# A change to a kernel

A Trainium2 kernel in raw Bass. Each change is traced through the code before it is run; then its result is given, and at the end why.

## The inputs

The reference program's inputs, by name, type and shape:

~~~text
x: float32 [8, 256, 512]
ctx_2048: float32 [8, 256, 512]
mask_BxS2_bk0: bool [8, 256]
L0_attn_q_weight: float32 [512, 512]
L0_attn_k_weight: float32 [512, 512]
L0_attn_v_weight: float32 [512, 512]
L0_attn_o_weight: float32 [512, 512]
L0_attn_q_bias: float32 [512]
L0_attn_k_bias: float32 [512]
L0_attn_v_bias: float32 [512]
L0_attn_o_bias: float32 [512]
L0_ffn_Wg: float32 [1408, 512]
L0_ffn_Wu: float32 [1408, 512]
L0_ffn_Wd: float32 [512, 1408]
L0_ffn_Wr: float32 [8, 512]
L0_ffn_Ag: float32 [8, 16, 512]
L0_ffn_Bg: float32 [8, 1408, 16]
L0_ffn_Au: float32 [8, 16, 512]
L0_ffn_Bu: float32 [8, 1408, 16]
L0_ffn_Ad: float32 [8, 16, 1408]
L0_ffn_Bd: float32 [8, 512, 16]
L1_attn_Wq: float32 [512, 512]
L1_attn_bq: float32 [512]
L1_attn_Wk: float32 [512, 512]
L1_attn_bk: float32 [512]
L1_attn_Wv: float32 [512, 512]
L1_attn_bv: float32 [512]
L1_attn_Wo: float32 [512, 512]
L1_attn_bo: float32 [512]
L1_xattn_ssm_kernel: float32 [32, 512]
L1_xattn_D: float32 [32]
L1_ffn_w1: float32 [2048, 512]
L1_ffn_b1: float32 [2048]
L1_ffn_ln_g: float32 [2048]
L1_ffn_ln_b: float32 [2048]
L1_ffn_w2: float32 [512, 2048]
L1_ffn_b2: float32 [512]
~~~

## The kernel

This version passes the check below. Parts that the changes do not touch are left out, as marked.

~~~python
from contextlib import ExitStack
import numpy as np
import concourse.bass as bass
from concourse import mybir
F32 = mybir.dt.float32
F32R = mybir.dt.float32r
BF16 = mybir.dt.bfloat16
ALU = mybir.AluOpType
ACT = mybir.ActivationFunctionType
AX = mybir.AxisListType
P = 128
B, T, D = 8, 256, 512
N = B * T
KT = D // P
CHUNK = 64
NC = N // CHUNK
# ... lines 17 to 22 left out
GROUPS1, HD1 = 8, 64
DFF, FT = 1408, 11
E_, R_ = 8, 16
INNER, IT = 2048, 16
SH, SD = 32, 8
TB = T // P
class Chain:
    def __init__(self, engine, sem, i=None, per=0):
        self.engine, self.sem, self.i, self.per, self.n = engine, sem, i, per, 0
    def step(self, instruction):
        instruction.then_inc(self.sem, 1)
        self.n += 1
        self.engine.wait_ge(self.sem, self.n if self.i is None else self.i * self.per + self.n)
    def close(self):
        assert self.i is None or self.n == self.per, (self.n, self.per)
class Maker:
    def __init__(self, nc, ctx):
        self.nc, self.ctx = nc, ctx
    def sb(self, name, shape, dt=F32, side="left"):
        return self.ctx.enter_context(self.nc.sbuf_tensor(name, shape, dt, side=side))
    def at(self, offset, name, shape, dt=F32):
        return self.nc.alloc_sbuf_tensor_at(name, shape, dt, offset=offset)
    def ps(self, name, shape, dt=F32):
        return self.ctx.enter_context(self.nc.psum_tensor(name, shape, dt))
# ... lines 47 to 57 left out
        mk = Maker(nc, ctx)
# ... lines 59 to 67 left out
        ones = mk.sb("a0_ones", [NC, P])
# ... lines 69 to 88 left out
        s_ = {n: sem(f"a0_{n}") for n in names}
# ... lines 90 to 311 left out
def attention0_core(nc, io, sem, keep):
    HALF = HEADS0 // 2
    SLOTS = HALF // 2
    NS = 2 * B
    RING = 3
# ... lines 317 to 322 left out
    ring_at, turn_at = {}, {}
# ... lines 324 to 345 left out
        mk = Maker(nc, ctx)
# ... lines 347 to 350 left out
        qs = [mk.sb(f"a1_qs{n}", [P, 2 * SLOTS, T], F32R) for n in range(2)]
        ks, vv = keep["ks"], keep["vv"]
        prob = mk.sb("a1_prob", [P, 4, 2, TB, T])
        rowmax = mk.sb("a1_rowmax", [P, 2, TB, HALF])
        negmax = mk.sb("a1_negmax", [HALF, 2, T], F32R)
        av = mk.sb("a1_av", [P, 2, HEADS0 // 4, T])
        rinv = mk.sb("a1_rinv", [P, 2, HALF])
        ctxt = mk.sb("a1_ctxt", [P, D])
        ring = [mk.ps(f"a1_ring{n}", [P, 512]) for n in range(RING)]
        sT = [mk.ps(f"a1_sT{n}", [P, 2, TB, T]) for n in range(2)]
        pav = mk.ps("a1_pav", [P, 2, T])
        ring_done, ring_read = sem("a1_ring_done"), sem("a1_ring_read")
# ... lines 363 to 365 left out
        sT_done, exp_done, av_done = sem("a1_sT_done"), sem("a1_exp_done"), sem("a1_av_done")
# ... lines 367 to 512 left out
                def claim(n):
                    if n >= RING:
                        pe.wait_ge(ring_read, n - RING + 1)
                    return ring[n % RING]
# ... lines 517 to 632 left out
    dst = staged_piece(raw, n)
# ... lines 634 to 636 left out
        src, dst = io["AuT" if a else "AgT"].rearrange("(k p) e -> p k e", p=P), dst.rearrange("p (k e) -> p k e", e=E_ * R_)
    else:
        src = io["AdT"].rearrange("(f p) e -> p f e", p=P)[:, AD_CUT[c][0]:AD_CUT[c][1], :]
        dst = dst.rearrange("p (f e) -> p f e", e=E_ * R_)
    sp.dma_start(dst, src).then_inc(landed, 16)
def attention0_finish(nc, io, sem, keep):
    NT = N // P
    RING, RR = 4, 8
# ... lines 645 to 647 left out
    rows = (Maker(nc, first).sb("x_first", [P, EARLY * TB, D], side="right"),
            fix.sb("x_rows1", [P, NT - EARLY * TB, D], side="right"))
# ... lines 650 to 654 left out
    with ExitStack() as ctx:
        mk = Maker(nc, ctx)
# ... lines 657 to 675 left out
        ones = mk.sb("a2_ones", [P, P])
# ... lines 677 to 690 left out
        s_ = {n: sem(f"a2_{n}") for n in names}
# ... lines 692 to 699 left out
        with nc.Block() as block:
# ... lines 701 to 760 left out
                dve.tensor_scalar(pdiag[:, :], keep["ident"][0:NC, 0:NC], peak[:, :], None, ALU.mult).then_inc(s_["pdiag_ready"], 1)
# ... lines 762 to 785 left out
                ch.step(dve.tensor_tensor(tdiag[:, :], tinv[0:NC, :], keep["ident"][0:NC, 0:NC], ALU.mult))
# ... lines 787 to 828 left out
            def _(act):
# ... lines 830 to 851 left out
                for i in range(B + 2):
                    if i + 2 < B:
                        rounded(i + 2)
                    for q in range(TB):
                        n = (i - 2) * TB + q
                        if 0 <= n < NT:
                            act.wait_ge(s_["root_ready"], n + 1)
                            act.activation(row_of(rows, n), row_of(rows, n), ACT.Identity, bias=stats[:, n, 8:9],
                                           scale=stats[:, n, 9:10])
# ... lines 861 to 897 left out
        mk = Maker(nc, ctx)
# ... lines 899 to 912 left out
def constants(nc, ctx):
    mk = Maker(nc, ctx)
    keep = dict(ident=mk.sb("ident", [P, P]), identb=mk.sb("identb", [P, P], BF16),
                neghalf=mk.sb("neghalf", [P, 1]))
    made = ctx.enter_context(nc.semaphore("identity_made"))
# ... lines 918 to 934 left out
def cross_attention(nc, io, sem, keep):
    NT = N // P
    HALF = HALF_FF
    rows, ct, cf, mask8, raw = (keep["rows1"][n] for n in ("rows", "ct", "cf", "mask8", "raw"))
# ... lines 939 to 955 left out
    with keep["rows1"]["held"], ExitStack() as ctx:
        mk = Maker(nc, ctx)
# ... lines 958 to 966 left out
        prob = gap[:, 2 * KT * P:2 * KT * P + 2 * T].rearrange("p (u t) -> p u t", u=2)
        probT = gap[:, 2 * KT * P + 2 * T:2 * KT * P + 4 * T].rearrange("p (u b t) -> p u b t", u=2, b=TB)
# ... lines 969 to 978 left out
        s_ = {n: sem(f"c_{n}") for n in names}
# ... lines 980 to 989 left out
        with nc.Block() as block:
# ... lines 991 to 1064 left out
            def _(act):
                for s in range(NT + 6):
# ... lines 1067 to 1074 left out
                    if 0 <= n < NT:
# ... lines 1076 to 1078 left out
                        act.activation(prob[:, n % 2, :], score[:, n % 2, :], ACT.Exp, bias=negmax[:, n:n + 1],
                                       accum_out=rowsum[:, n:n + 1]).then_inc(s_["exp_done"], 1)
# ... lines 1081 to 1147 left out
def attention1_front(mk, start):
    big = KT * D * 4
    return dict(w=[mk.at(start + h * 4 * big, f"d_w{h}", [P, 4, KT, D], F32R) for h in range(2)],
                high=mk.at(start + 8 * big, "d_high", [P, 2, 2, KT, T], F32R),
                xh=mk.at(start + 10 * big, "d_xh", [P, KT, T], F32R),
                xl=mk.at(start + 10 * big + big // 2, "d_xl", [P, KT, T], F32R),
                staging=[mk.at(start + (11 + n) * big, f"d_staging{n}", [P, KT, D]) for n in range(2)])
def expert_feedforward(nc, io, sem, keep):
    ER = E_ * R_
    SCALING = 2.0
    NS = B * FT
# ... lines 1159 to 1164 left out
    for step in range(-1, B + 1):
# ... lines 1166 to 1175 left out
    with own["rows"], own["held"], ExitStack() as ctx:
        mk = Maker(nc, ctx)
# ... lines 1178 to 1187 left out
        pick = mk.sb("f_pick", [P, 2, T])
        weigh = mk.sb("f_weigh", [P, 2, 2, T])
# ... lines 1190 to 1210 left out
        s_ = {n: sem(f"f_{n}") for n in names}
# ... lines 1212 to 1217 left out
        with nc.Block() as block:
# ... lines 1219 to 1263 left out
            def _(pe):
                def claim(item, b):
                    n = MISC[item, b]
                    if n >= 1:
                        pe.wait_ge(s_["misc_read"], n)
# ... lines 1269 to 1329 left out
                def down(t):
# ... lines 1331 to 1341 left out
                    if n < NS:
# ... lines 1343 to 1346 left out
                        for q in range(TB):
                            cols = slice(q * P, (q + 1) * P)
# ... lines 1349 to 1352 left out
                def turn_next(q):
# ... lines 1354 to 1356 left out
                    dst = gu[(NS - 3 + q) % 3][:, :, :].rearrange("p w t -> p (w t)")
# ... lines 1358 to 1369 left out
                for t in range(1, NS + 3):
                    b, s = t // FT, t % FT
                    ahead, tail = b + 1 < B, 1 <= b <= B
# ... lines 1373 to 1398 left out
            def _(act):
# ... lines 1400 to 1416 left out
                def fetch_masks(b, q):
# ... lines 1418 to 1420 left out
                    cols = slice(q * P, (q + 1) * P)
# ... lines 1422 to 1465 left out
                for t in range(NS + 3):
                    b, s = t // FT, t % FT
                    ahead, tail = b + 1 < B, 1 <= b < B
# ... lines 1469 to 1510 left out
            def _(dve):
# ... lines 1512 to 1555 left out
                def low_product(b):
                    dve.wait_ge(s_["a_done"], b + 1)
                    dve.wait_ge(s_["masks_ready"], (b + 1) * 2 * TB)
                    for j in range(2):
                        dve.tensor_tensor(raw_low[:, j, :, :], misc[:, :].rearrange("p (w t) -> p w t", w=2),
                                          pick[:, j, :].unsqueeze(1).broadcast_to([P, 2, T]), ALU.mult).then_inc(s_["low_ready"], 1)
# ... lines 1562 to 1580 left out
                def expand_low(e):
                    dve.wait_ge(s_["bg_high"], e + 1)
                    dve.tensor_tensor(bg[:, e % BR, 1, :, :], entry[:, e % 2, 0:2 * P].rearrange("p (w c) -> p w c", w=2),
                                      bg[:, e % BR, 0, :, :], ALU.subtract).then_inc(s_["bg_ready"], 1)
# ... lines 1585 to 1591 left out
                def take_one(b):
# ... lines 1593 to 1595 left out
                    dve.tensor_tensor(tw[:, 0, :], pt[0][:, 0:T], weigh[:, b % 2, 0, :], ALU.mult).then_inc(s_["one_read"], 1)
                def take_two(b):
                    dve.wait_ge(s_["taken"], (b + 1) * FT + 2)
                    dve.tensor_tensor(tw[:, 1, :], pt[1][:, 0:T], weigh[:, b % 2, 1, :], ALU.mult).then_inc(s_["two_read"], 1)
# ... lines 1600 to 1610 left out
                def normal(b):
                    for q in range(TB):
                        x = xt[:, b % XT, q, :]
                        dve.wait_ge(s_["root_ready"], b * TB + q + 1)
                        dve.tensor_scalar(x, x, stats[:, q, 6:7], stats[:, q, 9:10], ALU.subtract, ALU.mult
                                          ).then_inc(s_["x_ready"], 1)
                    dve.wait_ge(s_["x_ready"], (b + 1) * TB)
# ... lines 1618 to 1629 left out
                for t in range(NS + 3):
                    b, s = t // FT, t % FT
                    ahead, tail = b + 1 < B, b >= 1
# ... lines 1633 to 1655 left out
                    if tail and t < NS and s == 8:
                        normal(b - 1)
# ... lines 1658 to 1661 left out
                    if tail and t < NS and s == 3:
                        take_two(b - 1)
                    if tail and t < NS and s in (5, 6):
# ... lines 1665 to 1668 left out
                for q in range(TB):
                    dve.wait_ge(s_["nx_high"], q + 1)
                    src = gu[(NS - 3 + q) % 3][:, :, :].rearrange("p w t -> p (w t)").rearrange("p (k t) -> p k t", k=KT)
                    dve.tensor_tensor(nxl[:, :, q * P:(q + 1) * P], src, nxh[:, :, q * P:(q + 1) * P], ALU.subtract
                                      ).then_inc(s_["nx_low"], 1)
                for q in range(TB):
                    take_back(B - 1, q)
                normal(B - 1)
STAGES.append(expert_feedforward)
# ... lines 1678 to 1684 stand in the diff
    SUMMED = {(0, 0): 0, (0, 1): 1, (0, 2): 2, (1, 0): 3, (1, 1): 4, (1, 2): 5, (2, 0): 6, (2, 1): 7}
    MEANS_IN, SCALE_IN = 3, 3
    held = ExitStack()
    fix = Maker(nc, held)
    wmean, winv = fix.sb("g_wmean", [P, 2], side="right"), fix.sb("g_winv", [P, 2], side="right")
    front = keep["front1"]
# ... lines 1691 to 1698 stand in the diff
        return step + (0 if item[0] == "o" else 2 if item[0] == "x" else 1)
    ring_at = {}
    for step in STEPS:
        for item in ITEMS:
            if real(owner(step, item)) and (item[0] != "x" or owner(step, item)):
                ring_at[item, owner(step, item)] = len(ring_at)
    with ExitStack() as ctx:
        mk = Maker(nc, ctx)
        mk.sb("d_front", [P, FRONT // 4])
        beta = mk.sb("d_beta", [P, 2, KT])
        vrow = mk.sb("d_vrow", [P, D])
        orow = mk.sb("d_orow", [P, D])
# ... lines 1711 to 1724 stand in the diff
        wq = mk.sb("d_wq", [P, 2, INNER], BF16)
        offset = mk.sb("d_offset", [P, 2])
# ... lines 1727 to 1736 stand in the diff
        got_x = [sem(f"d_got_x{u}") for u in range(XT)]
        got_w = [sem(f"d_got_w{u}") for u in range(2)]
        sent_w = [sem(f"d_sent_w{u}") for u in range(2)]
        stored = sem("d_stored")
        wraw = [piece[:, :, :].rearrange("p k o -> p (k o)") for piece in staging]
        with nc.Block() as block:
            @block.sync
            def _(sp):
# ... lines 1745 to 1747 left out
                def load_piece(m):
                    if m < 2:
                        sp.wait_ge(s_["w_split"], m + 1)
                    elif m < PIECES + 2:
# ... lines 1752 to 1766 left out
                sp.dma_start(beta[:, :, :], io["b1qk"]).then_inc(s_["beta_in"], 16)
                load_x(1)
                sp.dma_start(vrow[:, :], io["b1v"].broadcast_to([P, D])).then_inc(s_["rows_in"], 16)
                sp.dma_start(orow[:, :], io["bo1"].broadcast_to([P, D])).then_inc(s_["rows_in"], 16)
# ... lines 1771 to 1795 left out
            def _(pool):
                pool.wait_ge(s_["rows_in"], 32)
                for step in STEPS:
# ... lines 1799 to 1802 left out
                    if real(b):
                        if b:
                            pool.wait_ge(s_["ring_read"], ring_at["x1", b] + 1)
                        else:
                            pool.wait_ge(got_x[0], 16)
                        for q in range(TB):
                            pool.tensor_tensor(xt[:, b, q, :], xt[:, b, q, :], orow[:, :], ALU.add
                                               ).then_inc(s_["orow_added"], 1)
                    b = step
                    if real(b):
                        for q in range(TB):
                            n = b * TB + q
                            pool.wait_ge(s_["var_ready"], n + 1)
# ... lines 1816 to 1821 left out
            def _(pe):
                def claim(item, b):
                    n = ring_at[item, b]
                    if n >= RING:
                        pe.wait_ge(s_["ring_read"], n - RING + 1)
                    return ring[n % RING]
                def turn_x(b, q):
                    dst = claim(f"x{q}", b)
                    pe.wait_ge(got_x[b % XT], 16 * (b // XT + 1))
                    for k in range(KT):
                        last = pe.transpose(dst[:, k * P:(k + 1) * P], xt[:, b, q, k * P:(k + 1) * P], keep["ident"][:, :])
                    last.then_inc(s_["ring_done"], 1)
                def project(b, wi, half):
                    dst = claim("qk"[wi] + str(half), b)
                    if half == 0 and wi == 0 and b:
                        pe.wait_ge(s_["ring_read"], ring_at["x1", b] + 1)
                    for f in range(2):
                        o, m = half * 2 + f, 0
                        for k in range(KT):
                            for hw, xs in ((0, xh), (1, xh), (0, xl)):
                                last = pe.matmul(dst[:, f * T:(f + 1) * T], w[hw][:, wi, k, o * P:(o + 1) * P], xs[:, k, :],
                                                 start=(m == 0), stop=(m == 3 * KT - 1))
                                m += 1
                    last.then_inc(s_["ring_done"], 1)
                def project_v(b, q):
                    dst, m = claim(f"v{q}", b), 0
                    pe.wait_ge(s_["w_split"], 1)
                    for k in range(KT):
                        for hw, xs in ((0, xh), (1, xh), (0, xl)):
                            last = pe.matmul(dst[:, :], xs[:, k, q * P:(q + 1) * P], w[hw][:, 2, k, :],
                                             start=(m == 0), stop=(m == 3 * KT - 1))
                            m += 1
                    last.then_inc(s_["ring_done"], 1)
# ... lines 1855 to 1900 stand in the diff
                    pe.wait_ge(s_["fl_done"], (b + 1) * PR)
                    pe.wait_ge(s_["w_split"], 2)
                    for k in range(KT):
                        for fs, hw in ((fh, 0), (fh, 1), (fl, 0)):
                            last = pe.matmul(dst[:, :], fs[:, k, q * P:(q + 1) * P], w[hw][:, 3, k, :],
# ... lines 1906 to 1925 stand in the diff
                        project_v(step + 1, 0)
                    if now:
                        values(step, PR - 1)
                    if nxt:
                        project_v(step + 1, 1)
                        scores(step + 1, 0)
                        scores(step + 1, 1)
                    if now:
# ... lines 1934 to 1947 stand in the diff
                    act.activation(w[0][:, n, :, :], staging[n % 2][:, :, :], ACT.Copy).then_inc(s_["w_high"], 1)
                def high_part(b, wi, half):
                    n = ring_at["qk"[wi] + str(half), b]
                    act.wait_ge(s_["ring_done"], n + 1)
                    for f in range(2):
# ... lines 1953 to 1961 stand in the diff
                        act.wait_ge(got_w[c % 2], 16 * (c // 2 + 1))
                        if c >= 2:
                            act.wait_ge(s_["wsum_ready"], c - 1)
                        act.activation(wq[:, c % 2, :], wraw[c % 2], ACT.Abs, accum_out=wsum[:, c:c + 1]
                                       ).then_inc(s_["wsum_ready"], 1)
                def scale_piece(c):
                    act.wait_ge(s_["winv_ready"], 2)
                    act.wait_ge(got_w[c % 2], 16 * (PIECES // 2 + c // 2 + 1))
                    act.activation(wraw[c % 2], wraw[c % 2], ACT.Identity, scale=winv[:, c // KT:c // KT + 1],
                                   bias=offset[:, 0:1]).then_inc(s_["w_scaled"], 1)
                def take_offset(c):
                    act.wait_ge(s_["w_clamped"], c + 1)
                    if c >= 2:
# ... lines 1975 to 1981 stand in the diff
                    if step == -1:
                        act.wait_ge(s_["beta_in"], 16)
                    for pr in range(PR):
                        if nxt:
                            high_part(step + 1, pr // 2, pr % 2)
# ... lines 1987 to 2017 stand in the diff
            @block.vector
            def _(dve):
                def split(n):
                    dve.wait_ge(s_["w_high"], n - 1)
                    dve.tensor_tensor(w[1][:, n, :, :], staging[n % 2][:, :, :], w[0][:, n, :, :], ALU.subtract
                                      ).then_inc(s_["w_split"], 1)
                def low_part(b, wi, half):
                    n = ring_at["qk"[wi] + str(half), b]
                    dve.wait_ge(s_["high_done"], b * 2 * KT + wi * KT + half * 2 + 2)
                    for f in range(2):
                        o = half * 2 + f
# ... lines 2029 to 2050 stand in the diff
                    dve.tensor_tensor(v[:, b % 2, q, :], ring[n % RING][:, :], vrow[:, :], ALU.add).then_inc(s_["ring_read"], 1)
                def residual(b, q):
                    n, x = ring_at[f"o{q}", b], xt[:, b, q, :]
                    dve.wait_ge(s_["ring_done"], n + 1)
                    dve.wait_ge(s_["orow_added"], b * TB + q + 1)
                    dve.tensor_tensor(x, ring[n % RING][:, :], x, ALU.add).then_inc(s_["ring_read"], 1)
                    dve.wait_ge(s_["ring_read"], n + 1)
                    tail.step(dve.bn_stats(stats[:, b, q, 0:6], x))
                    dve.bn_aggr(stats[:, b, q, 6:8], stats[:, b, q, 0:6]).then_inc(s_["var_ready"], 1)
                def normal(b, q):
                    x = xt[:, b, q, :]
                    dve.wait_ge(s_["root_ready"], b * TB + q + 1)
                    dve.tensor_scalar(x, x, stats[:, b, q, 6:7], stats[:, b, q, 1:2], ALU.subtract, ALU.mult
                                      ).then_inc(s_["x_ready"], 1)
                def means():
                    dve.wait_ge(s_["wall_ready"], 1)
                    for n in range(2):
                        mean = wmean[:, n:n + 1]
                        wm.step(dve.tensor_reduce(mean, wall[:, n * KT:(n + 1) * KT], AX.X, ALU.add))
                        wm.step(dve.tensor_scalar(mean, mean, 1.0 / (D * INNER), 1e-5, ALU.mult, ALU.max))
                        dve.reciprocal(winv[:, n:n + 1], mean).then_inc(s_["winv_ready"], 1)
                def clamp(c):
# ... lines 2073 to 2087 stand in the diff
                    if step == -1:
                        dve.wait_ge(s_["beta_in"], 16)
                    if real(step - 1):
                        normal(step - 1, 1)
                    for pr in range(PR):
                        if nxt:
# ... lines 2094 to 2116 stand in the diff
                    if now:
                        feature_low(step, PR - 1)
                    if nxt:
                        maxima(step + 1, 0)
                        maxima(step + 1, 1)
                    if SCALE_IN <= step < SCALE_IN + KT:
                        clamp(2 * (step - SCALE_IN))
                    if now:
# ... lines 2125 to 2145 stand in the diff
    return ap.rearrange("(b h i) f -> h b i f", b=B, i=2 * SD)[n]
def long_convolution(nc, io, sem, keep):
    NT = N // P
    FAR = SD // 2 - 1
    WIDE = SD + SD // 2
    BS = B * SD
    HALF = SD // 2
    COLS = HALF * SD + HALF
    YS = B * COLS
    RING = 4
    CR, QR, ZR = 3, 3, 2
    own_rows = Maker(nc, keep["ternary"]["held"]).sb("x_rows", [P, NT, D])
    keep["ternary"]["rows"] = rows = own_rows
    with ExitStack() as ctx:
        mk = Maker(nc, ctx)
# ... lines 2161 to 2169 left out
        py = [mk.ps(f"e_py{n}", [P, 512]) for n in range(RING)]
        pc = [mk.ps(f"e_pc{n}", [P, 512]) for n in range(2)]
# ... lines 2172 to 2175 left out
        s_ = {n: sem(f"e_{n}") for n in names}
# ... lines 2177 to 2194 left out
        with nc.Block() as block:
# ... lines 2196 to 2249 left out
            def _(act):
                def queries(n):
# ... lines 2252 to 2255 left out
                    dst = qx[:, n % QR, :, :, :, :].rearrange("p k b h w -> p (k b h) w")
                    act.activation(dst[:, :, 0:SD], src, ACT.Copy).then_inc(s_["q_ready"], 1)
                    act.activation(dst[:, :, SD:WIDE], src[:, :, 0:WIDE - SD], ACT.Copy).then_inc(s_["q_ready"], 1)
                def widen(n):
# ... lines 2260 to 2265 left out
                    dst = cx[:, n % CR, :, :, :, :].rearrange("p k b h w -> p (k b) h w")
                    act.activation(dst[:, :, :, 0:SD], src, ACT.Copy).then_inc(s_["c_wide"], 1)
                    act.activation(dst[:, :, :, SD:WIDE], src[:, :, :, 0:WIDE - SD], ACT.Copy).then_inc(s_["c_wide"], 1)
                def put(h):
# ... lines 2270 to 2272 left out
                    act.activation(pc[h % 2][:, 0:KT * BS].rearrange("p (n i) -> p n i", i=SD), every(h, 0, 1, SD)[:, :, 0, :],
                                   ACT.Copy).then_inc(s_["c_ready"], 1)
                def wraps(h):
                    act.wait_ge(s_["z_ready"], (h + 1) * KT)
                    for d in range(1, FAR + 1):
                        plane = planes[:, h % 2, :, HALF + d, :, :]
                        act.activation(plane[:, :, :, 0:d], plane[:, :, :, SD:SD + d], ACT.Copy).then_inc(s_["z_wrapped"], 1)
                def square(n):
                    act.wait_ge(s_["mean_ready"], n + 1)
                    act.activation(junk[:, n % 2, :], rows[:, n, :], ACT.Square, bias=stats[:, n, 1:2],
                                   accum_out=stats[:, n, 2:3]).then_inc(s_["square_ready"], 1)
                def normal(n):
                    act.wait_ge(s_["root_ready"], n + 1)
                    act.activation(rows[:, n, :], rows[:, n, :], ACT.Identity, bias=stats[:, n, 5:6], scale=stats[:, n, 4:5])
# ... lines 2287 to 2347 left out
            def _(dve):
# ... lines 2349 to 2360 left out
                def weigh(h):
                    u, n = h % 2, h // 2
                    if h % 2 == 0:
                        dve.wait_ge(s_["q_ready"], 2 * n + 2)
                    if h >= 2:
                        dve.wait_ge(s_["z_added"], h - 1)
                    for t in range(KT):
                        i = h * KT + t
                        dve.wait_ge(s_["y_done"], i + 1)
                        ys = py[i % RING][:, 0:YS].rearrange("p (b c) -> p b c", c=COLS)
                        y = ys[:, :, 0:HALF * SD].rearrange("p b (d i) -> p b d i", i=SD)
                        dve.tensor_tensor(own(u, t), y, query(t, h, 0, 1, HALF, SD), ALU.mult)
                        dve.tensor_tensor(opposite(u, t), ys[:, :, HALF * SD:COLS].unsqueeze(2).broadcast_to([P, B, 2, HALF]),
                                          query(t, h, HALF, HALF, 2, HALF), ALU.mult)
                        dve.tensor_tensor(moved(u, t), y[:, :, 1:1 + FAR, :], query(t, h, 0, 0, FAR, SD), ALU.mult
                                          ).then_inc(s_["z_ready"], 1)
# ... lines 2377 to 2393 left out
def ternary_feedforward(nc, io, sem, keep):
# ... lines 2395 to 2414 left out
    with own["held"], ExitStack() as ctx:
        mk = Maker(nc, ctx)
# ... lines 2417 to 2424 left out
        shift = mk.sb("g_shift", [P, INNER])
# ... lines 2426 to 2459 left out
        s_ = {n: sem(f"g_{n}") for n in names}
# ... lines 2461 to 2463 left out
        with nc.Block() as block:
# ... lines 2465 to 2513 left out
            def _(act):
# ... lines 2515 to 2524 left out
                for s in STEPS:
# ... lines 2526 to 2542 left out
                    if t is not None:
                        act.wait_ge(s_["mean_ready"], t + 1)
                        act.activation(junk[:, 0, :], ha[:, t % 3, :], ACT.Square, bias=hs[:, t, 1:2],
                                       accum_out=hs[:, t, 2:3]).then_inc(s_["var1"], 1)
                    t = tile_at(s, 0)
                    if t is not None:
# ... lines 2549 to 2551 left out
                        act.activation(q1f[:, t % 2, :, :], pq1[:, :].rearrange("p (k t) -> p k t", k=KT), ACT.Identity,
                                       bias=minus[:, :]).then_inc(s_["turn_read"], 1)
# ... lines 2554 to 2568 left out
            def _(pe):
                def claim(item):
                    n = turn_at[item]
                    if n >= 1:
                        pe.wait_ge(s_["turn_read"], n)
# ... lines 2574 to 2632 left out
            def _(dve):
# ... lines 2634 to 2637 left out
                def group_scales(g):
# ... lines 2639 to 2650 left out
                    high = lhigh[:, of].bitcast(F32)
# ... lines 2652 to 2664 left out
                dve.tensor_tensor(takes[:, 0:1], keep["ident"][0:4, 1:2], keep["ident"][0:4, 3:4], ALU.add).then_inc(s_["consts"], 1)
# ... lines 2666 to 2772 left out
        keep = constants(nc, ctx)
# ... lines 2774 to 2795 left out
~~~

## The check

Each version is built for the chip and then run in the instruction-level simulator with its race detector on. The run must end, and the outputs must be finite and agree with the reference within bounds. A version can fail by a data race, a semaphore race, a deadlock, NaN or inf, wrong values, a read of memory that it has not written, or a refusal by the build. The simulator fills memory that was never written with NaN and refuses most reads of bytes that still belong to an earlier tile. The race detector takes semaphore waits and drains, with what follows from them, as order. Queue order serves between TensorE's matmuls and transposes, except in the row-tile case below; on another engine it does not order a compute instruction's write after an earlier compute instruction's read, whatever the distance. It also counts as data races, when nothing orders them, two engines on one PSUM bank and 32-partition quadrant, reads included; two matmuls from different row tiles of one tiling mode into one bank and quadrant; and two Pool instructions in which different Q7 cores both read or both write the same 16 partitions, the cores being counted from each operand's start partition. A wait on an engine's compute instruction covers its earlier compute instructions. Most reads of SBUF or PSUM bytes last written under another tensor's name are refused, padding included.

## Change 1, to the kernel above

~~~diff
--- before.py
+++ after.py
@@ -1678,7 +1678,8 @@
 def attention1(nc, io, sem, keep):
     G = GROUPS1
     PR = G // 2
-    RING = 4
+    RING = 3
+    SETS = 2
     XT = 4
     STEPS = range(-2, B)
     PIECES = 2 * KT
@@ -1691,8 +1692,7 @@
     w, high, xh, xl, staging = (front[n] for n in ("w", "high", "xh", "xl", "staging"))
     keep["ternary"] = dict(held=held, wmean=wmean, winv=winv)
     SCALE = G ** -0.5
-    ITEMS = ("q0", "q1", "k0", "k1", "v0", "v1", "s00", "s01", "s10", "s11", "o0", "s20", "s21", "s30", "s31", "x0", "x1",
-             "o1", "max")
+    ITEMS = ("q0", "q1", "k0", "k1", "v0", "v1", "o0", "x0", "x1", "o1")
     def real(b):
         return 0 <= b < B
     def owner(step, item):
@@ -1711,14 +1711,12 @@
         xt = mk.sb("d_x", [P, B, TB, D])
         low = mk.sb("d_low", [P, 2, 2, KT, T], F32R)
         v = mk.sb("d_v", [P, 2, TB, D])
-        ones = mk.sb("d_ones", [P, HD1])
-        which = mk.sb("d_which", [P, PR])
-        pick = mk.sb("d_pick", [P, PR, P], F32R)
-        nmax = mk.sb("d_nmax", [P, TB, P])
-        nmaxT = mk.sb("d_nmaxT", [P, T], F32R)
-        prob = mk.sb("d_prob", [P, 4, 2, TB, T])
-        rinv = mk.sb("d_rinv", [P, 2, T])
-        feat = mk.sb("d_feat", [P, PR, T])
+        nmax = mk.sb("d_nmax", [P, PR, 2, TB])
+        shift = mk.sb("d_shift", [P, PR, 2, TB])
+        total = mk.sb("d_total", [P, PR, 2, TB])
+        rinv = mk.sb("d_rinv", [P, PR, 2, TB])
+        prob = mk.sb("d_prob", [P, PR, 2, TB, T])
+        probT = mk.sb("d_probT", [P, 2, 2, TB, T])
         fh = mk.sb("d_fh", [P, PR, T], F32R)
         fl = mk.sb("d_fl", [P, PR, T], F32R)
         stats = mk.sb("d_stats", [P, B, TB, 8])
@@ -1727,10 +1725,11 @@
         wsum = mk.sb("d_wsum", [P, PIECES])
         wall = mk.sb("d_wall", [P, PIECES])
         ring = [mk.ps(f"d_ring{n}", [P, 512]) for n in range(RING)]
-        st = mk.ps("d_st", [P, 2, TB, T])
-        pav = [mk.ps(f"d_pav{n}", [P, 2, T]) for n in range(2)]
-        names = ("rows_in", "beta_in", "w_high", "w_split", "made", "ring_done", "ring_read", "xh_done", "high_done", "sT_done", "exp_done",
-                 "av_done", "av_steps", "feat_done", "fh_done", "fl_done", "orow_added", "tail_steps", "var_ready",
+        square = [[mk.ps(f"d_square{u}{e}", [P, TB, T]) for e in range(2)] for u in range(SETS)]
+        pav = mk.ps("d_pav", [P, 2, T])
+        names = ("rows_in", "beta_in", "w_high", "w_split", "made", "ring_done", "ring_read", "xh_done", "high_done", "scores_done",
+                 "max_done", "shift_done", "exp_done", "rinv_done", "prob_ready", "turned_done", "even_done", "odd_done",
+                 "av_done", "fh_done", "fl_done", "orow_added", "tail_steps", "var_ready",
                  "eps_added", "root_ready", "x_ready", "wsum_ready", "wall_ready", "wmean_steps", "winv_ready", "w_scaled",
                  "w_clamped", "w_ready")
         s_ = {n: sem(f"d_{n}") for n in names}
@@ -1855,46 +1854,48 @@
                 def scores(b, pr):
                     if pr == 0:
                         pe.wait_ge(s_["ring_read"], ring_at["k1", b] + 1)
-                    dst = [claim(f"s{pr}{e}", b) for e in range(2)]
+                    n = b * PR + pr
+                    if pr >= SETS:
+                        pe.wait_ge(s_["exp_done"], 2 * TB * (n - SETS + 1))
+                    elif b:
+                        pe.wait_ge(s_["even_done"], (b - 1) * PR + PR - SETS + pr + 1)
+                        pe.wait_ge(s_["odd_done"], (b - 1) * PR + PR - SETS + pr + 1)
+                    dst = square[pr % SETS]
                     for q in range(TB):
                         cols = slice(q * P, (q + 1) * P)
                         for m, (qs, ks) in enumerate(((high, high), (high, low), (low, high))):
                             for e in range(2):
                                 rows = slice(e * HD1, (e + 1) * HD1)
-                                last = pe.matmul(dst[e][:, q * T:(q + 1) * T], qs[rows, b % 2, 0, pr, cols],
+                                last = pe.matmul(dst[e][:, q, :], qs[rows, b % 2, 0, pr, cols],
                                                  ks[rows, b % 2, 1, pr, :], start=(m == 0), stop=(m == 2))
                                 if q == TB - 1 and m == 2:
-                                    last.then_inc(s_["ring_done"], 1)
-                def turned_scores(b, pr):
-                    if pr == 0:
-                        pe.wait_ge(s_["ring_read"], ring_at["max", b] + 1)
+                                    last.then_inc(s_["scores_done"], 1)
+                def turn_probabilities(b, pr):
                     n = b * PR + pr
-                    if n >= 1:
-                        pe.wait_ge(s_["exp_done"], n)
-                    for t in range(TB):
-                        cols = slice(t * P, (t + 1) * P)
-                        for m, (ks, qs) in enumerate(((high, high), (low, high), (high, low))):
-                            for e in range(2):
-                                rows = slice(e * HD1, (e + 1) * HD1)
-                                pe.matmul(st[:, e, t, :], ks[rows, b % 2, 1, pr, cols], qs[rows, b % 2, 0, pr, :],
-                                          start=(m == 0), stop=False)
-                        for e in range(2):
-                            rows = slice(e * HD1, (e + 1) * HD1)
-                            last = pe.matmul(st[:, e, t, :], pick[rows, pr, :], nmaxT[rows, :], start=False, stop=True)
-                    last.then_inc(s_["sT_done"], 1)
+                    if pr < SETS:
+                        pe.wait_ge(s_["exp_done"], 2 * TB * (b * PR + PR - SETS + pr + 1))
+                    else:
+                        pe.wait_ge(s_["even_done"], n - SETS + 1)
+                        pe.wait_ge(s_["odd_done"], n - SETS + 1)
+                    pe.wait_ge(s_["prob_ready"], n + 1)
+                    for e in range(2):
+                        for t in range(TB):
+                            for q in range(TB):
+                                last = pe.transpose(square[pr % SETS][e][:, t, q * P:(q + 1) * P],
+                                                    prob[:, pr, e, q, t * P:(t + 1) * P], keep["ident"][:, :])
+                        last.then_inc(s_["turned_done"], 1)
                 def values(b, j):
                     n = b * PR + j
-                    pe.wait_ge(s_["exp_done"], n + 1)
+                    pe.wait_ge(s_["even_done"], n + 1)
+                    pe.wait_ge(s_["odd_done"], n + 1)
                     if n >= 2:
-                        pe.wait_ge(s_["feat_done"], n - 1)
+                        pe.wait_ge(s_["fl_done"], n - 1)
                     for t in range(TB):
                         for e in range(2):
                             g = 2 * j + e
-                            pe.matmul(pav[n % 2][e * HD1:(e + 1) * HD1, 0, :], v[:, b % 2, t, g * HD1:(g + 1) * HD1],
-                                      prob[:, n % 4, e, t, :], start=(t == 0), stop=(t == TB - 1), skip_group_check=True)
-                        for e in range(2):
-                            last = pe.matmul(pav[n % 2][e * HD1:(e + 1) * HD1, 1, :], ones[:, :], prob[:, n % 4, e, t, :],
-                                             start=False, stop=(t == TB - 1), skip_group_check=True)
+                            last = pe.matmul(pav[e * HD1:(e + 1) * HD1, n % 2, :], v[:, b % 2, t, g * HD1:(g + 1) * HD1],
+                                             probT[:, n % 2, e, t, :], start=(t == 0), stop=(t == TB - 1),
+                                             skip_group_check=True)
                     last.then_inc(s_["av_done"], 1)
                 def outputs(b, q):
                     dst, m = claim(f"o{q}", b), 0
@@ -1906,20 +1907,14 @@
                                              start=(m == 0), stop=(m == 3 * KT - 1))
                             m += 1
                     last.then_inc(s_["ring_done"], 1)
-                def turn_max(b):
-                    dst = claim("max", b)
-                    pe.wait_ge(s_["ring_read"], ring_at["s31", b] + 1)
-                    for q in range(TB):
-                        last = pe.transpose(dst[:, q * P:(q + 1) * P], nmax[:, q, :], keep["ident"][:, :])
-                    last.then_inc(s_["ring_done"], 1)
-                pe.wait_ge(s_["made"], 6)
+                pe.wait_ge(s_["made"], 2)
                 for step in STEPS:
                     now, nxt, far = real(step), real(step + 1), real(step + 2)
                     for pr in range(PR):
                         if nxt:
                             project(step + 1, pr // 2, pr % 2)
                         if now:
-                            turned_scores(step, pr)
+                            turn_probabilities(step, pr)
                             if pr >= 1:
                                 values(step, pr - 1)
                     if nxt:
@@ -1934,14 +1929,13 @@
                         outputs(step, 0)
                     if nxt:
                         scores(step + 1, 2)
-                        scores(step + 1, 3)
                     if far and step + 2:
                         turn_x(step + 2, 0)
                         turn_x(step + 2, 1)
+                    if nxt:
+                        scores(step + 1, 3)
                     if now:
                         outputs(step, 1)
-                    if nxt:
-                        turn_max(step + 1)
             @block.scalar
             def _(act):
                 def split(n):
@@ -1953,9 +1947,23 @@
                         o = half * 2 + f
                         act.activation(high[:, b % 2, wi, o, :], ring[n % RING][:, f * T:(f + 1) * T], ACT.Identity,
                                        bias=beta[:, wi, o:o + 1]).then_inc(s_["high_done"], 1)
+                def exponentials(b, pr):
+                    n = b * PR + pr
+                    act.wait_ge(s_["shift_done"], n + 1)
+                    for e in range(2):
+                        for q in range(TB):
+                            act.activation(prob[:, pr, e, q, :], square[pr % SETS][e][:, q, :], ACT.Exp, scale=SCALE,
+                                           bias=shift[:, pr, e, q:q + 1], accum_out=total[:, pr, e, q:q + 1]
+                                           ).then_inc(s_["exp_done"], 1)
+                def fetch_even(b, pr):
+                    n = b * PR + pr
+                    act.wait_ge(s_["turned_done"], 2 * n + 1)
+                    act.activation(probT[:, n % 2, 0, :, :], square[pr % SETS][0][:, :, :], ACT.Copy
+                                   ).then_inc(s_["even_done"], 1)
                 def feature_high(b, j):
-                    act.wait_ge(s_["feat_done"], b * PR + j + 1)
-                    act.activation(fh[:, j, :], feat[:, j, :], ACT.Copy).then_inc(s_["fh_done"], 1)
+                    n = b * PR + j
+                    act.wait_ge(s_["av_done"], n + 1)
+                    act.activation(fh[:, j, :], pav[:, n % 2, :], ACT.Copy).then_inc(s_["fh_done"], 1)
                 def magnitudes(step, place):
                     if (step, place) in SUMMED:
                         c = SUMMED[step, place]
@@ -1975,7 +1983,7 @@
                         act.wait_ge(sent_w[c % 2], 16 * (c // 2))
                     act.activation(wq[:, c % 2, :], wraw[c % 2], ACT.Identity, bias=offset[:, 1:2]
                                    ).then_inc(s_["w_ready"], 1)
-                act.wait_ge(s_["made"], 6)
+                act.wait_ge(s_["made"], 2)
                 split(2)
                 for step in STEPS:
                     now, nxt, far = real(step), real(step + 1), real(step + 2)
@@ -1987,31 +1995,30 @@
                         if step == -1 and pr == 3:
                             split(3)
                         if now:
-                            n = step * PR + pr
-                            act.wait_ge(s_["sT_done"], n + 1)
-                            if n >= 4:
-                                act.wait_ge(s_["av_done"], n - 3)
-                            act.activation(prob[:, n % 4, :, :, :], st[:, :, :, :], ACT.Exp, scale=SCALE).then_inc(s_["exp_done"], 1)
+                            fetch_even(step, pr)
                             if pr >= 2:
                                 feature_high(step, pr - 2)
                             if pr == 0 and step > SCALE_IN:
                                 scale_piece(2 * (step - SCALE_IN - 1) + 1)
                             if pr == 1:
                                 magnitudes(step, 0)
+                            if pr == 2 and step > SCALE_IN:
+                                take_offset(2 * (step - SCALE_IN - 1) + 1)
                     if now:
-                        if step > SCALE_IN:
-                            take_offset(2 * (step - SCALE_IN - 1) + 1)
                         feature_high(step, PR - 2)
+                        if SCALE_IN <= step < SCALE_IN + KT:
+                            scale_piece(2 * (step - SCALE_IN))
                         feature_high(step, PR - 1)
                         magnitudes(step, 1)
-                        if SCALE_IN <= step < SCALE_IN + KT:
-                            scale_piece(2 * (step - SCALE_IN))
-                    if far and step + 2:
-                        for q in range(TB):
-                            n = ring_at[f"x{q}", step + 2]
-                            act.wait_ge(s_["ring_done"], n + 1)
-                            act.activation(xh[:, :, q * P:(q + 1) * P], ring[n % RING][:, :].rearrange("p (k t) -> p k t", k=KT),
-                                           ACT.Copy).then_inc(s_["xh_done"], 1)
+                    for pr in range(PR):
+                        if nxt:
+                            exponentials(step + 1, pr)
+                        if far and step + 2 and pr == 1:
+                            for q in range(TB):
+                                n = ring_at[f"x{q}", step + 2]
+                                act.wait_ge(s_["ring_done"], n + 1)
+                                act.activation(xh[:, :, q * P:(q + 1) * P], ring[n % RING][:, :].rearrange("p (k t) -> p k t", k=KT),
+                                               ACT.Copy).then_inc(s_["xh_done"], 1)
                     magnitudes(step, 2)
                     if SCALE_IN <= step < SCALE_IN + KT:
                         take_offset(2 * (step - SCALE_IN))
@@ -2029,22 +2036,33 @@
                         last = dve.scalar_tensor_tensor(low[:, b % 2, wi, o, :], ring[n % RING][:, f * T:(f + 1) * T],
                                                         beta[:, wi, o:o + 1], high[:, b % 2, wi, o, :], ALU.add, ALU.subtract)
                     last.then_inc(s_["ring_read"], 1)
-                def features(b, j):
+                def fetch_odd(b, pr):
+                    n = b * PR + pr
+                    dve.wait_ge(s_["turned_done"], 2 * n + 2)
+                    dve.tensor_copy(probT[:, n % 2, 1, :, :], square[pr % SETS][1][:, :, :]).then_inc(s_["odd_done"], 1)
+                def feature_low(b, j):
                     n = b * PR + j
-                    dve.wait_ge(s_["av_done"], n + 1)
-                    av.step(dve.reciprocal(rinv[:, n % 2, :], pav[n % 2][:, 1, :]))
-                    if n >= PR:
-                        dve.wait_ge(s_["fl_done"], n - PR + 1)
-                    dve.tensor_tensor(feat[:, j, :], pav[n % 2][:, 0, :], rinv[:, n % 2, :], ALU.mult).then_inc(s_["feat_done"], 1)
-                def feature_low(b, j):
-                    dve.wait_ge(s_["fh_done"], b * PR + j + 1)
-                    dve.tensor_tensor(fl[:, j, :], feat[:, j, :], fh[:, j, :], ALU.subtract).then_inc(s_["fl_done"], 1)
+                    dve.wait_ge(s_["fh_done"], n + 1)
+                    dve.tensor_tensor(fl[:, j, :], pav[:, n % 2, :], fh[:, j, :], ALU.subtract).then_inc(s_["fl_done"], 1)
                 def maxima(b, pr):
+                    n = b * PR + pr
                     for e in range(2):
-                        n = ring_at[f"s{pr}{e}", b]
-                        dve.wait_ge(s_["ring_done"], n + 1)
-                        dve.tensor_reduce(nmax[:, :, e * HD1 + pr], ring[n % RING][:, :].rearrange("p (q t) -> p q t", t=T),
-                                          AX.X, ALU.max, negate=True).then_inc(s_["ring_read"], 1)
+                        dve.wait_ge(s_["scores_done"], 2 * n + e + 1)
+                        dve.tensor_reduce(nmax[:, pr, e, :], square[pr % SETS][e][:, :, :], AX.X, ALU.max, negate=True
+                                          ).then_inc(s_["max_done"], 1)
+                    dve.wait_ge(s_["max_done"], 2 * n + 2)
+                    dve.tensor_scalar(shift[:, pr, :, :], nmax[:, pr, :, :], SCALE, None, ALU.mult).then_inc(s_["shift_done"], 1)
+                def inverse_total(b, pr):
+                    n = b * PR + pr
+                    dve.wait_ge(s_["exp_done"], 2 * TB * (n + 1))
+                    dve.reciprocal(rinv[:, pr, :, :], total[:, pr, :, :]).then_inc(s_["rinv_done"], 1)
+                def weigh(b, pr):
+                    n = b * PR + pr
+                    dve.wait_ge(s_["rinv_done"], n + 1)
+                    square_of = prob[:, pr, :, :, :].rearrange("p e q t -> p (e q) t")
+                    dve.tensor_tensor(square_of, square_of,
+                                      rinv[:, pr, :, :].rearrange("p e q -> p (e q)").unsqueeze(2).broadcast_to([P, 2 * TB, T]),
+                                      ALU.mult).then_inc(s_["prob_ready"], 1)
                 def value_rows(b, q):
                     n = ring_at[f"v{q}", b]
                     dve.wait_ge(s_["ring_done"], n + 1)
@@ -2073,15 +2091,9 @@
                     dve.wait_ge(s_["w_scaled"], c + 1)
                     dve.tensor_scalar(wraw[c % 2], wraw[c % 2], ROUND - 1.0, ROUND + 1.0, ALU.max, ALU.min
                                       ).then_inc(s_["w_clamped"], 1)
-                av, tail, wm = (Chain(dve, s_[n]) for n in ("av_steps", "tail_steps", "wmean_steps"))
-                dve.memset(ones[:, :], 1.0).then_inc(s_["made"], 1)
-                dve.memset(nmax[:, :, :], 0.0).then_inc(s_["made"], 1)
-                dve.tensor_tensor(which[:, :], keep["ident"][:, 0:PR], keep["ident"][:, HD1:HD1 + PR], ALU.add
-                                  ).then_inc(s_["made"], 1)
+                tail, wm = (Chain(dve, s_[n]) for n in ("tail_steps", "wmean_steps"))
                 dve.memset(offset[:, 0:1], ROUND).then_inc(s_["made"], 1)
                 dve.memset(offset[:, 1:2], -ROUND).then_inc(s_["made"], 1)
-                dve.wait_ge(s_["made"], 5)
-                dve.tensor_copy(pick[:, :, :], which[:, :].unsqueeze(2).broadcast_to([P, PR, P])).then_inc(s_["made"], 1)
                 split(2)
                 for step in STEPS:
                     now, nxt, far = real(step), real(step + 1), real(step + 2)
@@ -2094,23 +2106,23 @@
                             low_part(step + 1, pr // 2, pr % 2)
                         if step == -1 and pr == 3:
                             split(3)
-                        if now and pr >= 2:
-                            features(step, pr - 2)
-                        if now and pr >= 3:
-                            feature_low(step, pr - 3)
+                        if now:
+                            if pr + 1 < PR:
+                                if pr + 1 >= SETS:
+                                    inverse_total(step, pr + 1)
+                                weigh(step, pr + 1)
+                            fetch_odd(step, pr)
+                            if pr >= 2:
+                                feature_low(step, pr - 2)
                         if pr == 1 and step > SCALE_IN:
                             clamp(2 * (step - SCALE_IN - 1) + 1)
                     if step == MEANS_IN:
                         means()
-                    if now:
-                        features(step, PR - 2)
-                        feature_low(step, PR - 3)
                     if step == -1:
                         dve.wait_ge(s_["rows_in"], 32)
                     if nxt:
                         value_rows(step + 1, 0)
                     if now:
-                        features(step, PR - 1)
                         feature_low(step, PR - 2)
                     if nxt:
                         value_rows(step + 1, 1)
@@ -2125,21 +2137,21 @@
                         residual(step, 0)
                     if nxt:
                         maxima(step + 1, 2)
-                        maxima(step + 1, 3)
-                    if now:
-                        normal(step, 0)
                     if far and step + 2:
                         for q in range(TB):
                             n = ring_at[f"x{q}", step + 2]
                             dve.wait_ge(s_["xh_done"], (step + 1) * TB + q + 1)
                             dve.tensor_tensor(xl[:, :, q * P:(q + 1) * P], ring[n % RING][:, :].rearrange("p (k t) -> p k t", k=KT),
                                               xh[:, :, q * P:(q + 1) * P], ALU.subtract).then_inc(s_["ring_read"], 1)
+                    if nxt:
+                        maxima(step + 1, 3)
+                        inverse_total(step + 1, 0)
+                        weigh(step + 1, 0)
                     if now:
+                        normal(step, 0)
                         residual(step, 1)
                     if nxt:
-                        n = ring_at["max", step + 1]
-                        dve.wait_ge(s_["ring_done"], n + 1)
-                        dve.tensor_copy(nmaxT[:, :], ring[n % RING][:, 0:T]).then_inc(s_["ring_read"], 1)
+                        inverse_total(step + 1, 1)
                 normal(B - 1, 1)
 STAGES.append(attention1)
 def by_heads(ap, n):
~~~

### Trace

1. Hunks in order.
- RING 4→3, SETS=2; ITEMS drops the score items and "max".
- SBUF: ones, which, pick, nmaxT, feat go; nmax, shift, total, rinv, prob [P,PR,2,TB,T], probT [P,2,2,TB,T] come.
- PSUM: st and the two pav tiles become four square tiles and one pav [P,2,T]; new semaphores.
- PE: scores writes square; turn_probabilities transposes prob into square; values reads probT into pav[.., n%2, :]; turn_max goes; "made" wait 6→2; scores 3 moves behind turn_x.
- ACT: exponentials, fetch_even, feature_high reading pav; take_offset, scale_piece and xh copies move.
- DVE: fetch_odd, feature_low reading pav, maxima, inverse_total, weigh; constants removed; order changes.

2. Space. PSUM: ring 3 banks, square 4 × (2·256·4 = 2048 B) = 4 banks, pav 2·256·4 = 2048 B = 1 bank; 8 in all, fits. SBUF: prob stays 16 KiB, probT adds 8 KiB; pick 2, nmax 1, nmaxT 1, rinv 2, feat 4 KiB go. The net change is a small fall. "made" now gets two memset increments, matching the waits of 2.

3. Operands. The transposes take fp32 prob and the fp32 ident into fp32 PSUM, 128×128. Exp reads PSUM with a [P,1] bias and a [P,1] accumulator in SBUF. feature_low has one PSUM input (pav) and one SBUF input (fh). weigh has two SBUF inputs starting at partition 0. All legal. In scores, rows 0:64 and 64:128 are different row tiles and write `dst[0]` and `dst[1]`, different banks.

4. square, batch 0. PR=4, SETS=2, TB=2. scores(0,0) and (0,1) write sets 0 and 1. maxima(0,0) waits scores_done 1 and 2, then increments shift_done. exponentials(0,0) waits shift_done≥1, so DVE's reads of both banks are over. scores(0,2) waits exp_done ≥ 4·(2−2+1) = 4, all Exps of pr 0. scores(0,3) waits 8. turn_probabilities(0,0) waits exp_done ≥ 4·(4−2+0+1) = 12, the Exps of pr 2, the last readers of set 0; pr 1 waits 16. pr 2 waits even_done and odd_done ≥ 1, the fetches of pr 0. scores(1,0) waits even/odd ≥ 0+4−2+0+1 = 3, the fetches of pr 2; scores(1,1) waits 4. For b=7, pr=1: 24+4 = 28, the fetches of (6,3). fetch_even reads bank e=0 and fetch_odd bank e=1, so in these fetches the two engines do not share one. These banks are ordered.

5. prob, probT, statistics. exponentials(1,0) overwrites prob[:,0]; it follows shift_done, scores_done and thus the earlier PE transposes of (0,0). weigh(0,0) waits rinv_done≥1, after `exp_done` ≥ 4. DVE order of rinv_done: (0,0), (0,1) in step −1, (0,2), (0,3) in step 0: counts 1 to 4 as n+1 requires; prob_ready likewise. fetch_even(0,2) overwrites probT slot 0, read by values(0,0); PE issues turn 0, turn 1, values 0, turn 2, and `turned_done ≥ 5` covers values(0,0). total[:,0] is rewritten by Exp(1,0) after shift_done of batch 1, a later DVE instruction than reciprocal(0,0). rinv[:,0] is rewritten after exp_done of batch 1, which follows PE's wait on prob_ready. shift[:,0] is rewritten after scores(1,0), behind the exp_done≥16 wait in turn (0,1). Each reuse has its wait.

6. pav: does anything keep the two slots apart? `pav = mk.ps("d_pav", [P, 2, T])` is a single 2048-byte tile, one bank. Slot 0 is columns 0–255 and slot 1 columns 256–511 of that bank, on all four quadrants. Before the change each slot was its own tile and bank. The Trainium skill, page "PSUM — Partial Sum Buffer", states that a different address in the same bank and quadrant still collides, reads included, and that guarding must go by bank and quadrant.

7. Step 0 by hand. PE: turn(0,0); turn(0,1), values(0,0); turn(0,2), values(0,1); turn(0,3), values(0,2); then values(0,3).
- values(0,0), n=0: writes slot 0, av_done=1.
- values(0,1), n=1: waits even/odd ≥ 2; `if n >= 2` is false, so no fl_done wait. It writes slot 1 on partitions 0–127.
- ACT: fetch_even 0, fetch_even 1, fetch_even 2, then `feature_high(step, pr - 2)` = feature_high(0,0), which waits only `av_done ≥ 1` and reads slot 0.
- What else precedes that read: fetch_even(0,2) waited turned_done≥5, raised by turn(0,2), which PE issues before values(0,1). That wait covers values(0,0), not values(0,1). high_part(1,1,0) waits on ring_done of project(1,1,0), also issued before values(0,1).
- In the other direction, values(0,1) waits even_done≥2, which is fetch_even(0,1), earlier on ACT than feature_high(0,0).
No semaphore orders the PE write of slot 1 against the ACT read of slot 0. Both follow turn(0,2) closely, so they also overlap in time. Two engines touch one bank and quadrant unordered.

8. The same bank with DVE. feature_low(0,0) follows fetch_odd(0,2), which waits turned_done≥6, again turn(0,2), then fh_done≥1. It is unordered against values(0,1) too. Later trips repeat this: values n waits `fl_done ≥ n - 1`, the reader of n−2 in its own slot, while feature_high(n−1) and feature_low(n−1) read the other slot. values(0,2) waits fl_done≥1 only, and feature_high(0,1) waits av_done≥2 after fetch_even(0,3), with values(0,2) free to run. At n=31 the wait is 30, leaving the readers of n=30 open. The written bits themselves are sound: each group finishes in PE order before the next `start=True`, which clears bits and not data.

9. Deadlock before that point? Step −1: PE scores(0,2) needs exp_done 4; ACT's exponentials(0,0) need maxima(0,0), which DVE issues earlier. turn_x(1,·) claims ring slots freed by low_part and value_rows, earlier on DVE. ACT's xh copies follow Exp(0,1) and precede Exp(0,2); PE issues scores(0,2), then turn_x; DVE runs maxima(0,2), xl, maxima(0,3). No cycle. Step 0: ring items q0,q1,k0,k1 of batch 1 are freed by low_part in order; turn(0,1) needs weigh(0,1), issued in DVE's pr=0 trip after low_part q0; values(0,2) needs feature_low(0,0), which depends only on values(0,0). Execution reaches the accesses of step 7.

10. Remaining places. fh[:,j] is rewritten after av_done of the next batch, behind outputs of the previous one on PE; fl follows through fh_done. The moved take_offset and scale_piece start at step 3, well after step 0; the sync-queue waits that pair with them are left out. The lines defining `real`/`owner` entries for the ring are unchanged apart from the shorter ITEMS, whose order matches PE's issue order q, k, v, o0, x0, x1, o1.

11. Weighing. Build limits hold, the square, prob and probT reuses close on their waits, and no cycle appears before step 0. The fault met first is in step 0: values(0,1) writes slot 1 of the one-bank pav while feature_high(0,0) and feature_low(0,0) read slot 0, with no wait in either direction. The lack of order holds on every schedule and recurs each trip. The forecast is a PSUM bank conflict reported as a data race.

Verdict before the run: it fails with a data race (chance of passing: 4 in 100).

### Result

The version failed with a data race.

~~~text
PsumBankConflict: PSUM bank conflict (core 0): Activation READ(d_pav) and the earlier PE WRITE(d_pav) both use PSUM bank 7, partitions 0-31, and nothing orders them: the earlier instruction is PE instruction #7557 and engine Activation is only synchronized with PE instructions through #7550.
Prior Instruction I-17527 :  PE Matmult out=[dt.float32@d_pav_set+256:[[512, 64], [1, 256]]] in=[dt.float32@d_probT_set+1280:[[2048, 128], [1, 256]], dt.float32@d_v_set+640:[[2048, 128], [1, 64]]] start_tensor_calc=False stop_tensor_calc=True tile_size=(128, 64) tile_position=(0, 0) 
Current Instruction I-19628 : ACT Activation wait:S[d_av_done]>=1 out=[dt.float32r@d_fh_set:[[1024, 128], [1, 256]]] in=[dt.float32@d_pav_set:[[512, 128], [1, 256]], 0, 1, 0] func=ActivationFunctionType.Copy  update:S[d_fh_done]++1
~~~

## Trying a fix

Steps 6 to 8 found this fault. The PE write in the message, at d_pav+256, is values(0,1) in slot 1; the Activation read waiting `av_done` ≥ 1 is feature_high(0,0) in slot 0, both in bank 7. All eight banks are taken, so values(n) has to wait for the readers of n−1.

~~~diff
--- before.py
+++ after.py
@@ -1889,6 +1889,6 @@
                     pe.wait_ge(s_["even_done"], n + 1)
                     pe.wait_ge(s_["odd_done"], n + 1)
-                    if n >= 2:
-                        pe.wait_ge(s_["fl_done"], n - 1)
+                    if n >= 1:
+                        pe.wait_ge(s_["fl_done"], n)
                     for t in range(TB):
                         for e in range(2):
~~~

feature_low(n−1) raises `fl_done` to n after waiting on `fh_done`, so one wait covers both readers, and feature_high(n) follows through `av_done`. The risk is a deadlock. values(0,1) needs fetches of turn(0,2), issued before it; values(0,2) needs those of turn(0,3); values(0,3) needs feature_low(0,2), behind value_rows(1,0), whose projection is already issued. No cycle appears. Space is unchanged. The left-out sync lines paired with the moved weight pieces remain a smaller risk. Chance of passing: 88 in 100.

The patched version passed the check.

The run confirms that the wait on `fl_done` ≥ n orders the shared bank and brings no deadlock; it was not run on a chip. The patch cures the fault. It gives up the overlap of values(n) with the readers of slot n−1, so the two slots of `pav` no longer serve as a double buffer. The forecast's remark on the sync lines rested on left-out code; the run ended without trouble there.

## Why change 1 failed

The rule comes from the message and from the Trainium skill, "PSUM — Partial Sum Buffer": two engines on one bank and quadrant must be ordered, even on disjoint columns. Before the change each `pav[n % 2]` was its own tile and bank, so waiting for the reader of n−2 sufficed. A chip would be harmed (not run): by that page, overlap raises PSUM_COLLISION and colliding reads mostly return wrong data.

The trace in hindsight. The deciding step was 7, resting on step 6's one-bank count. Step 9 is false in "feature_low(0,0), which depends only on values(0,0)": it also waits `fh_done` ≥ 1 and follows fetch_odd(0,2), which waits `turned_done` ≥ 6. All of these precede values(0,2), so no cycle follows. Step 8 is false in "each group finishes in PE order before the next `start=True`": within one `values` call the e=1 group starts while the e=0 group is still open, and the bits are sound there because the two groups write different quadrants (partitions 0–63 and 64–127). The first result settles steps 2 and 3: the build accepted the kernel, and the run reached step 0. Step 8's VectorE conflict was not reported; the one wait of the patched version closes it too. Step 8's "Later trips repeat this" and step 11's "recurs each trip" go too far: values(b,0) for b ≥ 1 waits for fetch_even(b,0) and fetch_odd(b,0), which stand behind feature_high(b−1,3) and feature_low(b−1,3) in their engines' order, so those readers are covered; the fault lies in values(b,1), values(b,2) and values(b,3). Step 10 rested on left-out sync-queue lines, and the moved take_offset, under `step > SCALE_IN`, starts at step 4, not 3. The patched version's pass bears out the reuses of steps 4 and 5 and the absence of a deadlock.

To carry over. When double-buffer slots are packed into one PSUM tile of 2 KiB, they share a bank: where they also share a 32-partition quadrant, check that a matmul into one slot is ordered against ScalarE and VectorE accesses to the other slot too, not just against the last reader of its own.
